# A change to a kernel

A Trainium2 kernel in raw Bass. Each change is traced through the code before it is run; then its result is given, and at the end why.

## The inputs

The reference program's inputs, by name, type and shape:

~~~text
L0_attn_x: float32 [1, 2048, 512]
L0_attn_W_DQ: float32 [128, 512]
L0_attn_W_UQ: float32 [2048, 128]
L0_attn_W_QR: float32 [1024, 128]
L0_attn_W_DKV: float32 [128, 512]
L0_attn_W_UK: float32 [2048, 128]
L0_attn_W_UV: float32 [2048, 128]
L0_attn_W_KR: float32 [64, 512]
L0_attn_W_O: float32 [512, 2048]
L0_ffn_weight: float32 [512, 512]
L0_ffn_lora_A: float32 [8, 16, 512]
L0_ffn_lora_B: float32 [8, 512, 16]
L0_ffn_router_w: float32 [8, 512]
~~~

## The kernel

This version passes the check below. Parts that the changes do not touch are left out, as marked.

~~~python
from contextlib import ExitStack
import concourse.bass as bass
from concourse import mybir
from concourse.alu_op_type import AluOpType as ALU
ACT = mybir.ActivationFunctionType
AX = mybir.AxisListType
F32 = mybir.dt.float32
F32R = mybir.dt.float32r
P = 128
SEQ = 2048
DIM = 512
KC = DIM // P
TILES = SEQ // P
HEADS = 16
LAT = 128
ROT = 64
HALF = ROT // 2
EXPERTS, RANK = 8, 16
# ... lines 19 to 21 left out
QK_SCALE = (P + ROT) ** -0.5
# ... lines 23 to 27 left out
GT = GROUP * P
# ... lines 29 to 35 left out
SMALL = C_Q - C_A
COUPLES = TILES // 2
CT = 2 * P
UNITS = 2 * COUPLES
UHEADS = HEADS // 2
HQ = UHEADS * CT
HW = HQ // 2
HH = UHEADS // 2
SK = 4 * P
SV = 2 * P
def since(eng, sem, count):
    if not isinstance(count, int) or count > 0:
# ... lines 48 to 78 stand in the diff
        def sb(name, shape, dt=F32):
            return ctx.enter_context(nc.sbuf_tensor(name, shape, dt))
        def ps(name, shape):
            return ctx.enter_context(nc.psum_tensor(name, shape, F32))
        def sem(name):
            return ctx.enter_context(nc.semaphore(name))
# ... lines 85 to 105 left out
        prod = [[w_stage[:, 2 * n + m // 2, (m % 2) * 512:(m % 2 + 1) * 512] for m in range(4)] for n in range(2)]
        rot_f = [x_all[:, 8 + 2 * n:10 + 2 * n, :] for n in range(2)]
        rot_hl = [x_all[:, 4 * n:4 * n + 4, :].bitcast(F32R).rearrange("p (w e) n -> p w e n", w=2) for n in range(2)]
# ... lines 109 to 138 left out
        turned = sem("turned")
# ... lines 140 to 165 left out
        block = ctx.enter_context(nc.Block())
# ... lines 167 to 218 left out
        def _(pool):
            nc.gpsimd.memset(ident[:, :], 0.0).then_inc(cleared, 1)
            nc.gpsimd.memset(keep.causal[:, :], P_MAX).then_inc(cleared, 1)
            nc.gpsimd.memset(eps[:, :], EPS).then_inc(constants, 1)
            for e in range(EXPERTS):
                nc.gpsimd.memset(order[:, e:e + 1], float(EXPERTS - e)).then_inc(constants, 1)
            for t in (keep.cos, keep.sin, raw(keep.cq_h[:, :]), raw(keep.cq_l[:, :])):
                nc.gpsimd.memset(t[:, SEQ:SEQ + CT], 0.0).then_inc(constants, 1)
            pool.wait_ge(cleared, 2)
            nc.gpsimd.affine_select(out=ident[:, :], in_=ident[:, :], compare_op=ALU.not_equal, fill=1.0,
                                    base=0, pattern=[[-1, P]], channel_multiplier=1).then_inc(constants, 1)
            nc.gpsimd.affine_select(out=keep.causal[:, :], in_=keep.causal[:, :], compare_op=ALU.is_ge, fill=0.0,
                                    base=0, pattern=[[1, CT]], channel_multiplier=-1).then_inc(constants, 1)
            nc.gpsimd.memset(keep.ones[:, :], 1.0).then_inc(constants, 1)
# ... lines 233 to 549 left out
FULL, CORNER, LATE = range(3)
class Unit:
    def __init__(self, couple, par, added):
        self.couple, self.par = couple, par
# ... lines 554 to 556 left out
        self.has_next = not (last and par == 1)
        self.has_second = not last
        self.next_couple = couple + par
def sweep(eng, pair):
    def two(t, unit, k, prev):
        pair(t, unit, k, 0, FULL, prev)
        pair(t + 1, unit, k + 1, 1, FULL, FULL)
    def units(m, before, added, prev):
        for par in range(2):
            unit = Unit(m, par, added + par * (4 * m + 2))
            t = before + par * (2 * m + 2)
            pair(t, unit, 2 * m, 0, CORNER, prev)
            pair(t + 1, unit, 2 * m + 1, 1, LATE, CORNER)
            prev = LATE
# ... lines 571 to 579 stand in the diff
    eng.reg_mov(done, 12)
    eng.reg_mov(adds, 16)
    with eng.Fori(2, COUPLES - 1) as m:
        units(m, eng.snap(done, min_val=12, max_val=PAIRS), eng.snap(adds, min_val=16, max_val=2 * PAIRS), FULL)
        eng.reg_add(done, done, 4 * m + 4)
        eng.reg_add(adds, adds, 8 * m + 4)
    before = PAIRS - 4 * COUPLES
    units(COUPLES - 1, before, 2 * before - 2 * (UNITS - 2), FULL)
# ... lines 588 to 594 stand in the diff
            return ctx.enter_context(nc.sbuf_tensor(name, shape, dt))
        def sem(name):
# ... lines 597 to 617 stand in the diff
        exp_done = sem("exp_done")
        clipped = sem("clipped")
        high_done = sem("high_done")
        begun = sem("begun")
        summed = sem("summed")
        split = sem("split")
        weighed = sem("weighed")
        out_read = sem("out_read")
# ... lines 626 to 632 left out
        passed = sem("passed")
        scattered = sem("scattered")
        first_scattered = sem("first_scattered")
        summed_up = sem("summed_up")
        sums_read = sem("sums_read")
# ... lines 638 to 648 stand in the diff
                eng.dma_start(raw(rot_hh[par][rows:rows + ROT, :]).rearrange("r (q n) -> r q n", q=4),
                               mine[:, 0, :, :].rearrange("a (q f) (e n) -> (f e) (a q) n", q=4, e=2)).then_inc(signal, 16)
            for c in range(2):
# ... lines 652 to 654 left out
        def _(sp):
            loads_before = sp.alloc_register("loads_before")
            def pair(t, unit, k, slot, kind, prev):
                loaded = 16 * t
                if not isinstance(t, int):
                    sp.reg_mov(loads_before, loaded)
                    loaded = sp.snap(loads_before, min_val=0, max_val=16 * PAIRS)
                since(sp, scored, 2 * (t - 1))
                since(sp, keys_in, loaded)
                sp.dma_start(raw(key_slot[slot][:, :]), one_of(keys, k)).then_inc(keys_in, 16)
# ... lines 665 to 675 stand in the diff
                for c in range(2):
                    rest = slice((1 - c) * ROT, (2 - c) * ROT)
                    nc.gpsimd.memset(chunks(raw(rot_l0[n][rest, :]))[:, :, c, :], 0.0).then_inc(zeroed, 1)
            def store(n):
                pool.wait_ge(out_read, 2 * n + 2)
                pool.dma_start(one_of(heads_out, n), head_rows[:, :]).then_inc(heads_stored, 16)
                pool.wait_ge(sums_read, n + 1)
                pool.dma_start(one_of(sums_out, n).rearrange("(q g) t -> q (g t)", g=2),
                               sums[0:P:32, :]).then_inc(sums_stored, 16)
            queries = pool.alloc_register("queries")
            pool.reg_mov(queries, 3)
            def during(n, par, first=False, has_next=True, has_second=True):
                if has_next:
                    since(pool, passed, 16 * n)
                    pool.wait_ge(q_scored, queries)
                    pool.reg_add(queries, queries, 2)
                    gather(pool, n + 1, 1 - par, scattered)
                if not first:
                    store(n - 1)
                if has_second:
                    pool.wait_ge(r_step, 4 * n + 4)
                    pool.dma_start(turned[bass.ds(n + 2, 1), :, :, :].rearrange("a w p n -> p (a w) n"),
                                   raw(rot_hl[:, :, :, :]).rearrange("p w e n -> p w (e n)")).then_inc(passed, 16)
            during(0, 0, first=True)
            during(1, 1)
# ... lines 701 to 716 stand in the diff
                tokens = bass.ds(couple * CT, CT)
                for h in range(HH):
                    head = heads * UHEADS + half * HH + h
# ... lines 720 to 722 left out
                    mm = pe.matmul(out, keep.absorb_l[:, w], keep.cq_h[:, tokens], start=False, stop=True)
                mm.then_inc(q_scored, 1)
            def rotary(couple, heads):
                tokens = bass.ds(couple * CT, CT)
                for n in range(4):
# ... lines 728 to 731 left out
                    mm = pe.matmul(out, keep.qr_l[:, w], keep.cq_h[:, tokens], start=False, stop=True)
                mm.then_inc(r_scored, 1)
            def sum_up(par, bank):
                for q in range(4):
                    mm = pe.matmul(bank[q * 32:(q + 1) * 32, :], keep.ones[:, :],
                                   total[par][:, q * 512:(q + 1) * 512], start=True, stop=True)
                mm.then_inc(summed_up, 1)
# ... lines 739 to 761 left out
            ROWS = (slice(0, ROT), slice(ROT, P))
# ... lines 763 to 816 left out
            def pair(t, unit, k, slot, kind, prev):
# ... lines 818 to 827 left out
                if kind == CORNER:
                    pe.wait_ge(q_split, 2 * n + 2)
                    pe.wait_ge(first_scattered, 16 * SPREADS)
# ... lines 831 to 836 stand in the diff
                    pe.wait_ge(values_in, 16 * t)
# ... lines 838 to 843 stand in the diff
                    if prev == CORNER:
                        since(pe, out_read, 2 * n)
                    weigh(t - 1, 1, 1 - slot, prev, kind == CORNER, n if prev == CORNER and unit.has_second else None)
                if kind == CORNER:
                    if prev is not None:
                        pe.wait_ge(summed, unit.added)
                        pe.wait_ge(out_read, 2 * n - 1)
                        sum_up(1 - par, out_ps[:, 0, :])
                    if unit.has_next:
# ... lines 853 to 858 stand in the diff
                    if unit.has_second:
                        since(pe, out_read, 2 * n)
                        rotary(unit.couple + 1, par)
# ... lines 862 to 874 stand in the diff
                act.wait_ge(q_scored, 2 * unit + half + 1)
                nc.scalar.copy(q_h[par][:, half * HW:(half + 1) * HW], score_ps[:, half, :]).then_inc(q_high, 1)
            def read_out(unit, half):
                if half == 0:
                    since(act, heads_stored, 16 * unit)
                nc.scalar.copy(head_rows[:, half * HW:(half + 1) * HW],
                               out_ps[:, 2 * half:2 * half + 2, :]).then_inc(out_read, 1)
            def read_sums(n, bank):
                act.wait_ge(summed_up, n + 1)
                since(act, sums_stored, 16 * n)
                nc.scalar.copy(sums[:, :], bank[:, 0:512]).then_inc(sums_read, 1)
            def pair(t, unit, k, slot, kind, prev):
                n, par = unit.n, unit.par
                width = HW // 2 if kind == LATE else HW
                def exponential(half):
# ... lines 890 to 895 left out
                    if kind == CORNER and prev is not None:
                        act.wait_ge(summed, unit.added + half - 1)
                    nc.scalar.activation(prob[half][:, 0:width], score_ps[:, half, 0:width], ACT.Exp,
                                         scale=QK_SCALE).then_inc(exp_done, 1)
                def high(half):
                    act.wait_ge(clipped, 2 * t + half + 1)
                    since(act, weighed, 2 * t + half - 1)
                    nc.scalar.copy(prob_h[half][:, 0:width], prob[half][:, 0:width]).then_inc(high_done, 1)
                def begin(half):
                    since(act, summed_up, n - 1)
                    act.wait_ge(clipped, 2 * t + half + 1)
                    nc.scalar.copy(total[par][:, half * HW:(half + 1) * HW], prob[half][:, :]).then_inc(begun, 1)
                if kind != CORNER:
# ... lines 909 to 914 stand in the diff
                    act.wait_ge(weighed, 2 * t - 1)
                    read_out(n - 1, 0)
# ... lines 917 to 920 left out
                if prev is not None:
                    read_sums(n - 1, out_ps[:, 0, :])
                    act.wait_ge(weighed, 2 * t)
                    read_out(n - 1, 1)
# ... lines 925 to 939 stand in the diff
                dve.wait_ge(q_high, 2 * unit + half + 1)
                cols = slice(half * HW, (half + 1) * HW)
                nc.vector.tensor_tensor(q_l[par][:, cols], score_ps[:, half, :], q_h[par][:, cols],
                                        ALU.subtract).then_inc(q_split, 1)
            def turn(n, couple):
                dve.wait_ge(r_scored, n + 1)
                tokens = bass.ds(couple * CT, CT)
                cos, sin = (w[:, tokens].unsqueeze(1).to_broadcast([P, 2, CT]) for w in (keep.cos, keep.sin))
                even, odd = (out_ps[:, 2 + eo, :].rearrange("p (g t) -> p g t", g=2) for eo in range(2))
                for out, rows, angle in zip(prod, (even, even, odd, odd), (cos, sin, sin, cos)):
                    nc.vector.tensor_tensor(out[:, :].rearrange("p (g t) -> p g t", g=2), rows, angle,
                                            ALU.mult).then_inc(r_read, 1)
# ... lines 952 to 985 left out
            def pair(t, unit, k, slot, kind, prev):
# ... lines 987 to 990 left out
                if prev == FULL:
                    dve.wait_ge(summed, unit.added - 2 if kind == CORNER else unit.added + 2 * k)
# ... lines 993 to 998 left out
                if kind == FULL:
                    dve.wait_ge(summed, unit.added + 2 * k + 1)
                if kind != CORNER:
                    add(t, par, 0, kind)
                low(t, 1, kind)
                if kind == CORNER:
# ... lines 1005 to 1010 stand in the diff
                    if kind == LATE and isinstance(unit.couple, int) and unit.couple == 0:
                        add_turned(n)
                        split_turned(n)
                    if kind == FULL and prev == LATE:
# ... lines 1015 to 1200 stand in the diff
                finish(2 * n, 0, n)
# ... lines 1202 to 1219 stand in the diff
            gates(TILES - 1, 1)
            finish(TILES - 2, 0, COUPLES - 1)
            finish(TILES - 1, 1, COUPLES - 1)
def program(nc, x, w_all, w_uq, w_uk, w_qr, lora_b, w_uv, w_o, cos, sin, out):
    keys = nc.dram_tensor("keys", [TILES, P, SK], F32, kind="Internal").ap()
    values = nc.dram_tensor("values", [TILES, P, SV], F32, kind="Internal").ap()
    linear = nc.dram_tensor("linear", [TILES, P, DIM], F32, kind="Internal").ap()
    heads_rows = nc.dram_tensor("heads_rows", [UNITS, P, HQ], F32, kind="Internal").ap()
    sums = nc.dram_tensor("sums_rows", [UNITS, UHEADS, CT], F32, kind="Internal").ap()
    inverses = nc.dram_tensor("inverses", [UNITS, UHEADS, CT], F32, kind="Internal").ap()
    turned = nc.dram_tensor("turned", [UNITS, 2, P, 1024], F32, kind="Internal").ap()
    with ExitStack() as ctx:
        with ExitStack() as first_phases:
# ... lines 1233 to 1240 stand in the diff
    x = L0_attn_x.reshape(SEQ, DIM)
    kr_even, kr_odd = L0_attn_W_KR[0::2], L0_attn_W_KR[1::2]
    w_all = np.concatenate([L0_ffn_weight, L0_ffn_lora_A.reshape(ER, DIM), L0_ffn_router_w, L0_attn_W_DKV,
# ... lines 1244 to 1256 left out
def kernel(**inputs):
# ... lines 1258 to 1262 left out
    args = [nc.dram_tensor(n, a.shape, mybir.dt.from_np(a.dtype), kind="ExternalInput").ap() for n, a in arrays.items()]
    args.append(nc.dram_tensor("out", (SEQ, DIM), F32, kind="ExternalOutput").ap())
    program(nc, *args)
    result = run_bass_kernel_spmd(nc, [arrays], core_ids=[0])
    return result.results[0]["out"].reshape(1, SEQ, DIM)
~~~

## The check

Each version is built for the chip and then run in the instruction-level simulator with its race detector on. The run must end, and the outputs must be finite and agree with the reference within bounds. A version can fail by a data race, a semaphore race, a deadlock, NaN or inf, wrong values, a read of memory that it has not written, or a refusal by the build. The simulator fills memory that was never written with NaN and refuses most reads of bytes that still belong to an earlier tile.

## Change 1, to the kernel above

~~~diff
--- before.py
+++ after.py
@@ -48,31 +48,37 @@
         eng.wait_ge(sem, count)
 def raw(ap):
     return ap.bitcast(F32)
+WO_FIRST = 13
+def homes(nc, ctx, side, words, sets):
+    made = []
+    for tensors in sets:
+        with ExitStack() as lent:
+            made.append([lent.enter_context(nc.sbuf_tensor(name, [P, width], dt, side=side)) for name, width, dt in tensors])
+    ctx.enter_context(nc.sbuf_tensor("home_of_" + sets[0][0][0], [P, words], F32, side=side))
+    return made
 class Persistent:
     def __init__(self, nc, ctx):
         def sb(name, shape, dt):
             return ctx.enter_context(nc.sbuf_tensor(name, shape, dt))
-        self.cos = sb("cos", [P, SEQ + CT], F32)
-        self.sin = sb("sin", [P, SEQ + CT], F32)
-        self.absorb_h = sb("absorb_h", [P, HQ], F32R)
-        self.absorb_l = sb("absorb_l", [P, HQ], F32R)
-        self.qr_h = sb("qr_h", [P, 2 * GT], F32R)
-        self.qr_l = sb("qr_l", [P, 2 * GT], F32R)
-        self.cq_h = sb("cq_h", [P, SEQ + CT], F32R)
-        self.cq_l = sb("cq_l", [P, SEQ + CT], F32R)
+        ((self.cos, self.sin, self.qr_h, self.qr_l), (self.wo_first,),
+         (self.rows_h, self.rows_l, self.scale, self.x_in)) = homes(nc, ctx, "left", 2 * (SEQ + CT) + 4 * GT, (
+            (("cos", SEQ + CT, F32), ("sin", SEQ + CT, F32), ("qr_h", 2 * GT, F32R), ("qr_l", 2 * GT, F32R)),
+            (("wo_first", WO_FIRST * DIM, F32),),
+            (("rows_h0", HQ, F32R), ("rows_l0", HQ, F32R), ("scale0", HQ, F32), ("x_in0", DIM, F32))))
+        ((self.absorb_h, self.absorb_l, self.cq_h, self.cq_l),
+         (self.merged_h, self.x_in1)) = homes(nc, ctx, "left", 2 * HQ + 2 * (SEQ + CT), (
+            (("absorb_h", HQ, F32R), ("absorb_l", HQ, F32R), ("cq_h", SEQ + CT, F32R), ("cq_l", SEQ + CT, F32R)),
+            (("merged_h", HEADS * DIM, F32R), ("x_in1", DIM, F32))))
         self.causal = sb("causal", [P, CT], F32)
         self.ones = sb("ones", [P, 32], F32)
 class Top:
     def __init__(self, nc, ctx):
         self.head_rows = ctx.enter_context(nc.sbuf_tensor("head_rows", [P, HQ], F32, side="right"))
         self.sums = ctx.enter_context(nc.sbuf_tensor("sums", [P, 512], F32, side="right"))
-        with ExitStack() as lent:
-            self.q_h, self.q_l, self.rot_hh, self.rot_l0 = (
-                lent.enter_context(nc.sbuf_tensor(name, [P, HQ], F32R, side="right"))
-                for name in ("q_h0", "q_l0", "rot_hh0", "rot_l0"))
-            self.total = lent.enter_context(nc.sbuf_tensor("total0", [P, HQ], F32, side="right"))
-        self.wo = ctx.enter_context(nc.sbuf_tensor("wo", [P, HEADS, DIM], F32, side="right"))
-        self.uv = ctx.enter_context(nc.sbuf_tensor("uv", [P, HEADS, LAT], F32, side="right"))
+        (self.q_h, self.q_l, self.rot_hh, self.rot_l0), (self.merged_l,) = homes(nc, ctx, "right", 4 * HQ, (
+            (("q_h0", HQ, F32R), ("q_l0", HQ, F32R), ("rot_hh0", HQ, F32R), ("rot_l00", HQ, F32R)),
+            (("merged_l", HEADS * DIM, F32R),)))
+        (self.total,), (self.rows,) = homes(nc, ctx, "right", HQ, ((("total0", HQ, F32),), (("rows0", HQ, F32),)))
 def prepare(nc, keep, x, w_all, w_uq, w_uk, w_qr, lora_b, cos, sin, keys, values, linear, turned_out):
     ctx = ExitStack()
     with ctx:
@@ -571,9 +577,12 @@
             if not (isinstance(m, int) and m == 0):
                 two(t + 2, unit, 0, LATE)
                 prev = FULL
+                closing = isinstance(m, int) and m == COUPLES - 1
                 if not (isinstance(m, int) and m == 1):
-                    with eng.Fori(1, m) as n:
+                    with eng.Fori(1, m - 1 if closing else m) as n:
                         two(t + 2 + 2 * n, unit, 2 * n, FULL)
+                if closing:
+                    two(t + 2 * m, unit, 2 * m - 2, FULL)
     units(0, 0, 0, None)
     units(1, 4, 4, LATE)
     done, adds = eng.alloc_register("pairs_done"), eng.alloc_register("adds_done")
@@ -588,7 +597,7 @@
 PAIRS = 2 * COUPLES * (COUPLES + 1)
 EARLY = UNITS - 2
 SPREADS = 4
-def attend(nc, keep, top, keys, values, turned, w_uv, w_o, heads_out, sums_out, inverses):
+def attend_and_combine(nc, keep, top, keys, values, turned, w_uv, w_o, heads_out, sums_out, inverses, x, linear, out):
     ctx = ExitStack()
     with ctx:
         def sb(name, shape, dt=F32):
@@ -597,21 +606,38 @@
             return ctx.enter_context(nc.semaphore(name))
         key_slot = [sb(f"key_slot{n}", [P, SK], F32R) for n in range(2)]
         value_slot = [sb(f"value_slot{n}", [P, SV], F32R) for n in range(2)]
-        q_h = [top.q_h, sb("q_h1", [P, HQ], F32R)]
-        q_l = [top.q_l, sb("q_l1", [P, HQ], F32R)]
-        rot_hh = [top.rot_hh, sb("rot_hh1", [P, HQ], F32R)]
-        rot_l0 = [top.rot_l0, sb("rot_l01", [P, HQ], F32R)]
+        (q_h1, q_l1, rot_hh1, rot_l01), (rows_h1, rows_l1, lin_in1, gate1, late_sums) = homes(nc, ctx, "left", 4 * HQ, (
+            (("q_h1", HQ, F32R), ("q_l1", HQ, F32R), ("rot_hh1", HQ, F32R), ("rot_l01", HQ, F32R)),
+            (("rows_h1", HQ, F32R), ("rows_l1", HQ, F32R), ("lin_in1", DIM, F32), ("gate1", DIM, F32), ("late_sums", CT, F32))))
+        q_h, q_l, rot_hh, rot_l0 = [top.q_h, q_h1], [top.q_l, q_l1], [top.rot_hh, rot_hh1], [top.rot_l0, rot_l01]
         prob = [sb(f"prob{n}", [P, HW]) for n in range(2)]
         prob_h = [sb(f"prob_h{n}", [P, HW], F32R) for n in range(2)]
         prob_l = [sb(f"prob_l{n}", [P, HW], F32R) for n in range(2)]
         total = [top.total, sb("total1", [P, HQ])]
         head_rows, sums = top.head_rows, top.sums
-        prod = [sb(f"prod{n}", [P, 512]) for n in range(4)]
-        rot_f = sb("rot_f", [P, 2, 512])
-        rot_hl = sb("rot_hl", [P, 2, 2, 512], F32R)
+        (*prod, rot_f, rot_hl), (wo_rest, uv_flat), (rows1, scale1, lin_in0, gate0) = homes(nc, ctx, "left", 10 * 512, (
+            (*((f"prod{n}", 512, F32) for n in range(4)), ("rot_f", 2 * 512, F32), ("rot_hl", 4 * 512, F32R)),
+            (("wo_rest", (HEADS - WO_FIRST) * DIM, F32), ("uv", HEADS * LAT, F32)),
+            (("rows1", HQ, F32), ("scale1", HQ, F32), ("lin_in0", DIM, F32), ("gate0", DIM, F32))))
+        rot_f = rot_f[:, :].rearrange("p (e n) -> p e n", e=2)
+        rot_hl = rot_hl[:, :].rearrange("p (w e n) -> p w e n", w=2, e=2)
         early_sums = sb("early_sums", [EARLY * UHEADS, CT])
         score_ps = ctx.enter_context(nc.psum_tensor("score_ps", [P, 2, HW], F32))
         out_ps = ctx.enter_context(nc.psum_tensor("out_ps", [P, 4, 512], F32))
+        def by_heads(ap, width):
+            return ap.rearrange("p (h n) -> p h n", n=width)
+        wo_parts = [by_heads(keep.wo_first[:, :], DIM), by_heads(wo_rest[:, :], DIM)]
+        wo = [wo_parts[h // WO_FIRST][:, h % WO_FIRST, :] for h in range(HEADS)]
+        uv = by_heads(uv_flat[:, :], LAT)
+        merged_h, merged_l = by_heads(keep.merged_h[:, :], DIM), by_heads(top.merged_l[:, :], DIM)
+        rows, scale, rows_h, rows_l = ([by_heads(ap[:, :], P) for ap in pair] for pair in (
+            (top.rows, rows1), (keep.scale, scale1), (keep.rows_h, rows_h1), (keep.rows_l, rows_l1)))
+        x_in, lin_in, gate = ([ap[:, :] for ap in pair] for pair in (
+            (keep.x_in, keep.x_in1), (lin_in0, lin_in1), (gate0, gate1)))
+        late_sums = late_sums[0:(UNITS - EARLY) * UHEADS, :]
+        result = [sb(f"result{n}", [P, DIM]) for n in range(2)]
+        merge_ps = [score_ps[:, b // 2, (b % 2) * DIM:(b % 2 + 1) * DIM] for b in range(4)]
+        sum_ps = [score_ps[:, par, 0:DIM] for par in range(2)]
         zeroed = sem("zeroed")
         keys_in, values_in = sem("keys_in"), sem("values_in")
         scored = sem("scored")
@@ -638,11 +664,33 @@
         weights_in = sem("weights_in")
         early_in, inverted, inverses_out = sem("early_in"), sem("inverted"), sem("inverses_out")
         heads_stored, sums_stored = sem("heads_stored"), sem("sums_stored")
+        last_stored = sem("last_stored")
+        late_in = sem("late_in")
+        merged = sem("merged")
+        merge_high = sem("merge_high")
+        merge_split = sem("merge_split")
+        rows_in = [sem(f"rows_in{n}") for n in range(2)]
+        scale_in = [sem(f"scale_in{n}") for n in range(2)]
+        scale_spread = [sem(f"scale_spread{n}") for n in range(2)]
+        gate_in = [sem(f"gate_in{n}") for n in range(2)]
+        scaled = sem("scaled")
+        rows_high = sem("rows_high")
+        rows_split = sem("rows_split")
+        sigmoid = sem("sigmoid")
+        gated = sem("gated")
+        projected = [sem(f"projected{n}") for n in range(2)]
+        times = [sem(f"times{n}") for n in range(2)]
+        finished = sem("finished")
+        stored = [sem(f"stored{n}") for n in range(2)]
         block = ctx.enter_context(nc.Block())
         def one_of(ap, n):
             return ap[bass.ds(n, 1), :, :].rearrange("a p n -> (a p) n")
         def chunks(ap):
             return ap.rearrange("r (h c n) -> r h c n", h=2, c=2)
+        x_tiles = x.rearrange("(t p) n -> t p n", p=P)
+        out_tiles = out.rearrange("(t p) n -> t p n", p=P)
+        def closes(unit, kind, k, before):
+            return not unit.has_next and kind == FULL and isinstance(k, int) and k == 2 * unit.couple - before
         def gather(eng, n, par, signal):
             mine = turned[bass.ds(n, 1), :, :, :]
             for rows in (0, ROT):
@@ -665,11 +713,67 @@
                 since(sp, weighed, 2 * (t - 1))
                 since(sp, values_in, loaded)
                 sp.dma_start(raw(value_slot[slot][:, :]), one_of(values, k)).then_inc(values_in, 16)
+                if not unit.has_next and kind == FULL and isinstance(k, int) and k == 1:
+                    sp.wait_ge(merge_split, HEADS)
+                    sp.wait_ge(summed_up, UNITS - 1)
+                    sp.wait_ge(heads_stored, 16 * (UNITS - 2))
+                    sp.wait_ge(inverses_out, 16)
+                    for par in range(2):
+                        load_rows(par, par)
+                        load_scale(par, par)
+                    load_rest(0, 0)
+            def load_rows(t, par):
+                since(sp, rows_split, 2 * (t - 1))
+                tokens = slice(par * P, (par + 1) * P)
+                for half in range(2):
+                    unit, heads = bass.ds(t - par + half, 1), slice(half * UHEADS, (half + 1) * UHEADS)
+                    sp.dma_start(rows[par][:, heads, :], heads_out[unit, :, :].rearrange(
+                        "a p (h t) -> (a p) h t", t=CT)[:, :, tokens]).then_inc(rows_in[par], 16)
+            def load_scale(t, par):
+                sp.dma_start(scale[par][0:1, :, :], inverses[bass.ds(t - par, 2), :, par * P:(par + 1) * P].rearrange(
+                    "u h t -> (u h) t").unsqueeze(0)).then_inc(scale_in[par], 16)
+            def load_rest(t, par):
+                since(sp, finished, t - 1)
+                sp.dma_start(x_in[par], one_of(x_tiles, t)).then_inc(gate_in[par], 16)
+                sp.dma_start(lin_in[par], one_of(linear, t)).then_inc(gate_in[par], 16)
+            def store(t, par):
+                sp.wait_ge(finished, t + 1)
+                sp.dma_start(one_of(out_tiles, t), result[par][:, :]).then_inc(stored[par], 16)
+            def tile(t, par):
+                load_rows(t + 2, par)
+                load_scale(t + 2, par)
+                load_rest(t + 2, par)
+                store(t, par)
             sweep(sp, pair)
+            load_rows(2, 0)
+            load_scale(2, 0)
+            sp.wait_ge(scored, 2 * PAIRS)
+            load_rest(1, 1)
+            load_rows(3, 1)
+            load_scale(3, 1)
+            sp.wait_ge(out_read, 2 * UNITS)
+            sp.dma_start(one_of(heads_out, UNITS - 1), head_rows[:, :]).then_inc(last_stored, 16)
+            sp.wait_ge(sums_read, UNITS)
+            sp.dma_start(sums_out[UNITS - 1].rearrange("(q g) t -> q (g t)", g=2), sums[0:P:32, :]).then_inc(last_stored, 16)
+            sp.wait_ge(sums_stored, 16 * (UNITS - 1))
             sp.wait_ge(heads_stored, 16 * (UNITS - 1))
-            sp.wait_ge(sums_stored, 16 * (UNITS - 1))
-            sp.wait_ge(weights_in, 32)
-            sp.wait_ge(inverses_out, 16)
+            sp.wait_ge(last_stored, 32)
+            sp.dma_start(late_sums, sums_out[EARLY:UNITS].rearrange("u h t -> (u h) t")).then_inc(late_in, 16)
+            for par in range(2):
+                load_rest(2 + par, par)
+                store(par, par)
+            sp.wait_ge(inverted, 2)
+            sp.dma_start(inverses[EARLY:UNITS].rearrange("u h t -> (u h) t"), late_sums).then_inc(inverses_out, 16)
+            with sp.Fori(1, COUPLES - 2) as n:
+                for par in range(2):
+                    tile(2 * n + par, par)
+            sp.wait_ge(inverses_out, 32)
+            for par in range(2):
+                tile(TILES - 4 + par, par)
+            for par in range(2):
+                store(TILES - 2 + par, par)
+            for par in range(2):
+                sp.wait_ge(stored[par], 16 * COUPLES)
         @block.gpsimd
         def _(pool):
             for n in range(2):
@@ -701,16 +805,41 @@
             with pool.Fori(1, COUPLES - 1) as m:
                 for par in range(2):
                     during(2 * m + par, par)
+            pool.wait_ge(passed, 16 * (UNITS - 2))
+            pool.dma_start(wo_parts[0], w_o[:, 0:WO_FIRST, :]).then_inc(weights_in, 16)
+            pool.dma_start(wo_parts[1], w_o[:, WO_FIRST:HEADS, :]).then_inc(weights_in, 16)
+            pool.dma_start(uv, w_uv.rearrange("p (h l) -> p h l", h=HEADS)).then_inc(weights_in, 16)
             during(UNITS - 2, 0, has_second=False)
             pool.wait_ge(sums_stored, 16 * EARLY)
             pool.dma_start(early_sums[:, :], sums_out[0:EARLY].rearrange("u h t -> (u h) t")).then_inc(early_in, 16)
-            pool.wait_ge(scored, 2 * (PAIRS - 2 * COUPLES) + 1)
-            pool.dma_start(top.wo[:, :, :], w_o).then_inc(weights_in, 16)
             during(UNITS - 1, 1, has_next=False, has_second=False)
-            pool.wait_ge(summed_up, UNITS - 1)
-            pool.dma_start(top.uv[:, :, :], w_uv.rearrange("p (h l) -> p h l", h=HEADS)).then_inc(weights_in, 16)
             pool.wait_ge(inverted, 1)
             pool.dma_start(inverses[0:EARLY].rearrange("u h t -> (u h) t"), early_sums[:, :]).then_inc(inverses_out, 16)
+            def spread(par):
+                nc.gpsimd.partition_broadcast(scale[par], scale[par][0:1, :, :], channels=P).then_inc(scale_spread[par], 1)
+            pool.wait_ge(scale_in[0], 16)
+            spread(0)
+            pool.wait_ge(rows_in[0], 32)
+            pool.wait_ge(scale_spread[0], 1)
+            for half in range(2):
+                heads = slice(half * UHEADS, (half + 1) * UHEADS)
+                nc.gpsimd.tensor_tensor(rows[0][:, heads, :], rows[0][:, heads, :], scale[0][:, heads, :],
+                                        ALU.mult).then_inc(scaled, 1)
+            pool.wait_ge(scale_in[1], 16)
+            spread(1)
+            for half in range(2):
+                heads = slice(half * UHEADS, (half + 1) * UHEADS)
+                pool.wait_ge(rows_high, half + 1)
+                nc.gpsimd.tensor_tensor(rows_l[0][:, heads, :], rows[0][:, heads, :], rows_h[0][:, heads, :],
+                                        ALU.subtract).then_inc(rows_split, 1)
+            loaded = [pool.alloc_register(f"loaded{n}") for n in range(2)]
+            for register in loaded:
+                pool.reg_mov(register, 32)
+            with pool.Fori(1, COUPLES):
+                for par in range(2):
+                    pool.wait_ge(scale_in[par], loaded[par])
+                    pool.reg_add(loaded[par], loaded[par], 16)
+                    spread(par)
         @block.tensor
         def _(pe):
             def latent(couple, heads, half):
@@ -831,6 +960,8 @@
                     since(pe, scattered, 16 * SPREADS * n)
                 if kind == LATE and unit.has_next:
                     pe.wait_ge(q_split, 2 * n + 3)
+                if kind == LATE and not unit.has_next:
+                    pe.wait_ge(merge_split, HEADS - 2)
                 since(pe, exp_done, 2 * t - 1)
                 scores(0, par, slot, kind)
                 if prev in (LATE, FULL):
@@ -838,6 +969,8 @@
                     weigh(t - 1, 0, 1 - slot, prev, kind == CORNER)
                 if kind == LATE and unit.has_next:
                     pe.wait_ge(q_split, 2 * n + 4)
+                if kind == LATE and not unit.has_next:
+                    pe.wait_ge(merge_split, HEADS)
                 since(pe, exp_done, 2 * t)
                 scores(1, par, slot, kind)
                 if prev is not None:
@@ -853,6 +986,13 @@
                         for half in range(2):
                             pe.wait_ge(exp_done, 2 * t + 1 + half)
                             latent(unit.next_couple, 1 - par, half)
+                    else:
+                        pe.wait_ge(weights_in, 48)
+                        for h in range(HEADS):
+                            if h % 2 == 0 and h < 4:
+                                pe.wait_ge(exp_done, 2 * t + 1 + h // 2)
+                            since(pe, merge_split, h - 3)
+                            pe.matmul(merge_ps[h % 4], uv[:, h, :], wo[h], start=True, stop=True).then_inc(merged, 1)
                     pe.wait_ge(values_in, 16 * (t + 1))
                     since(pe, sums_read, n)
                     weigh(t, 0, slot, CORNER, False)
@@ -862,13 +1002,29 @@
             latent(0, 0, 0)
             latent(0, 0, 1)
             pe.wait_ge(zeroed, 4)
+            def project(t, par):
+                for half in range(2):
+                    pe.wait_ge(rows_split, 2 * t + half + 1)
+                    for h in range(half * UHEADS, (half + 1) * UHEADS):
+                        pe.matmul(sum_ps[par], rows_h[par][:, h, :], merged_h[:, h, :], start=(h == 0), stop=False)
+                        pe.matmul(sum_ps[par], rows_h[par][:, h, :], merged_l[:, h, :], start=False, stop=False)
+                        mm = pe.matmul(sum_ps[par], rows_l[par][:, h, :], merged_h[:, h, :],
+                                       start=False, stop=(h == HEADS - 1))
+                mm.then_inc(projected[par], 1)
             sweep(pe, pair)
+            pe.wait_ge(exp_done, 2 * PAIRS - 1)
+            project(0, 0)
             pe.wait_ge(values_in, 16 * PAIRS)
             for half in range(2):
                 weigh(PAIRS - 1, half, 1, FULL, True)
+            pe.wait_ge(summed, 2 * (PAIRS - UNITS))
+            sum_up(1, score_ps[:, 0, DIM:2 * DIM])
             pe.wait_ge(exp_done, 2 * PAIRS)
-            pe.wait_ge(summed, 2 * (PAIRS - UNITS))
-            sum_up(1, score_ps[:, 0, 0:512])
+            project(1, 1)
+            with pe.Fori(1, COUPLES) as n:
+                for par in range(2):
+                    pe.wait_ge(times[par], n)
+                    project(2 * n + par, par)
         @block.scalar
         def _(act):
             def latent_high(unit, par, half):
@@ -909,6 +1065,8 @@
                     for half in range(2):
                         exponential(half)
                         high(half)
+                        if closes(unit, kind, k, 2):
+                            high_half(0, 0, half)
                     return
                 exponential(0)
                 if prev is not None:
@@ -925,15 +1083,42 @@
                 if unit.has_next:
                     latent_high(n + 1, 1 - par, 0)
                     latent_high(n + 1, 1 - par, 1)
+                else:
+                    for h in range(HEADS):
+                        act.wait_ge(merged, h + 1)
+                        nc.scalar.copy(merged_h[:, h, :], merge_ps[h % 4]).then_inc(merge_high, 1)
                 begin(1)
+            def high_half(t, par, half):
+                heads = slice(half * UHEADS, (half + 1) * UHEADS)
+                act.wait_ge(scaled, 2 * t + half + 1)
+                nc.scalar.copy(rows_h[par][:, heads, :], rows[par][:, heads, :]).then_inc(rows_high, 1)
+            def high_rows(t, par, n):
+                since(act, projected[par], n)
+                for half in range(2):
+                    high_half(t, par, half)
+            def gates(par, n):
+                act.wait_ge(gate_in[par], 32 * (n + 1))
+                since(act, times[par], n)
+                nc.scalar.activation(gate[par], lin_in[par], ACT.Sigmoid).then_inc(sigmoid, 1)
             gather(act, 0, 0, first_scattered)
             for half in range(2):
                 latent_high(0, 0, half)
             sweep(act, pair)
+            high_rows(1, 1, 0)
+            high_rows(2, 0, 1)
             for half in range(2):
                 act.wait_ge(weighed, 2 * PAIRS - 1 + half)
                 read_out(UNITS - 1, half)
-            read_sums(UNITS - 1, score_ps[:, 0, :])
+            read_sums(UNITS - 1, score_ps[:, 0, DIM:2 * DIM])
+            gates(0, 0)
+            gates(1, 0)
+            gates(0, 1)
+            high_rows(3, 1, 1)
+            gates(1, 1)
+            with act.Fori(2, COUPLES) as n:
+                for par in range(2):
+                    high_rows(2 * n + par, par, n)
+                    gates(par, n)
         @block.vector
         def _(dve):
             def latent_low(unit, par, half):
@@ -1005,6 +1190,13 @@
                     if unit.has_next:
                         latent_low(n + 1, 1 - par, 0)
                         latent_low(n + 1, 1 - par, 1)
+                    else:
+                        dve.wait_ge(early_in, 16)
+                        nc.vector.reciprocal(early_sums[:, :], early_sums[:, :]).then_inc(inverted, 1)
+                        for h in range(HEADS):
+                            dve.wait_ge(merge_high, h + 1)
+                            nc.vector.tensor_tensor(merged_l[:, h, :], merge_ps[h % 4], merged_h[:, h, :],
+                                                    ALU.subtract).then_inc(merge_split, 1)
                     if unit.has_second:
                         turn(n, unit.couple + 1)
                 if unit.has_second:
@@ -1015,186 +1207,33 @@
                         add_turned(n)
                     if kind == FULL and isinstance(k, int) and k == 1:
                         split_turned(n)
-                if not unit.has_next and kind == FULL and isinstance(k, int) and k == 1:
-                    dve.wait_ge(early_in, 16)
-                    nc.vector.reciprocal(early_sums[:, :], early_sums[:, :]).then_inc(inverted, 1)
             latent_low(0, 0, 0)
             latent_low(0, 0, 1)
             sweep(dve, pair)
             dve.wait_ge(summed, 2 * (PAIRS - UNITS) - 2)
             add(PAIRS - 1, 1, 1, FULL)
-def combine(nc, top, x, heads_in, sums_in, inverses, linear, out):
-    ctx = ExitStack()
-    with ctx:
-        def sb(name, shape, dt=F32):
-            return ctx.enter_context(nc.sbuf_tensor(name, shape, dt))
-        def sem(name):
-            return ctx.enter_context(nc.semaphore(name))
-        SCALED, SPLIT = (4, 7), (10, 13)
-        late_sums = sb("late_sums", [(UNITS - EARLY) * UHEADS, CT])
-        merged_h = sb("merged_h", [P, HEADS, DIM], F32R)
-        merged_l = sb("merged_l", [P, HEADS, DIM], F32R)
-        rows = [sb(f"rows{n}", [P, HEADS, P]) for n in range(2)]
-        scale = [sb(f"scale{n}", [P, HEADS, P]) for n in range(2)]
-        rows_h = [sb(f"rows_h{n}", [P, HEADS, P], F32R) for n in range(2)]
-        rows_l = [sb(f"rows_l{n}", [P, HEADS, P], F32R) for n in range(2)]
-        x_in = [sb(f"x_in{n}", [P, DIM]) for n in range(2)]
-        lin_in = [sb(f"lin_in{n}", [P, DIM]) for n in range(2)]
-        gate = [sb(f"gate{n}", [P, DIM]) for n in range(2)]
-        result = [sb(f"result{n}", [P, DIM]) for n in range(2)]
-        merge_ps = ctx.enter_context(nc.psum_tensor("merge_ps", [P, 4, DIM], F32))
-        sum_ps = ctx.enter_context(nc.psum_tensor("sum_ps", [P, 2, DIM], F32))
-        last_stored = sem("last_stored")
-        sums_loaded = sem("sums_loaded")
-        inverted = sem("inverted")
-        inverses_stored = sem("inverses_stored")
-        merged = sem("merged")
-        merge_high = sem("merge_high")
-        merge_split = sem("merge_split")
-        rows_in = [sem(f"rows_in{n}") for n in range(2)]
-        scale_in = [sem(f"scale_in{n}") for n in range(2)]
-        scale_spread = [sem(f"scale_spread{n}") for n in range(2)]
-        gate_in = [sem(f"gate_in{n}") for n in range(2)]
-        scaled = sem("scaled")
-        rows_high = sem("rows_high")
-        rows_split = sem("rows_split")
-        sigmoid = sem("sigmoid")
-        gated = sem("gated")
-        projected = [sem(f"projected{n}") for n in range(2)]
-        times = [sem(f"times{n}") for n in range(2)]
-        finished = sem("finished")
-        stored = [sem(f"stored{n}") for n in range(2)]
-        block = ctx.enter_context(nc.Block())
-        def tile_of(ap, t):
-            return ap[bass.ds(t, 1), :, :].rearrange("a p n -> (a p) n")
-        x_tiles = x.rearrange("(t p) n -> t p n", p=P)
-        out_tiles = out.rearrange("(t p) n -> t p n", p=P)
-        @block.sync
-        def _(sp):
-            def load_rows(t, par):
-                since(sp, rows_split, 2 * (t - 1))
-                tokens = slice(par * P, (par + 1) * P)
-                for half in range(2):
-                    unit, heads = bass.ds(t - par + half, 1), slice(half * UHEADS, (half + 1) * UHEADS)
-                    sp.dma_start(rows[par][:, heads, :], heads_in[unit, :, :].rearrange(
-                        "a p (h t) -> (a p) h t", t=CT)[:, :, tokens]).then_inc(rows_in[par], 16)
-            def load_scale(t, par):
-                sp.dma_start(scale[par][0:1, :, :], inverses[bass.ds(t - par, 2), :, par * P:(par + 1) * P].rearrange(
-                    "u h t -> (u h) t").unsqueeze(0)).then_inc(scale_in[par], 16)
-            def load_rest(t, par):
-                since(sp, finished, t - 1)
-                sp.dma_start(x_in[par][:, :], tile_of(x_tiles, t)).then_inc(gate_in[par], 16)
-                sp.dma_start(lin_in[par][:, :], tile_of(linear, t)).then_inc(gate_in[par], 16)
-            def store(t, par):
-                sp.wait_ge(finished, t + 1)
-                sp.dma_start(tile_of(out_tiles, t), result[par][:, :]).then_inc(stored[par], 16)
-            for par in range(2):
-                load_rows(par, par)
-                load_scale(par, par)
-                load_rest(par, par)
-            sp.dma_start(tile_of(heads_in, UNITS - 1), top.head_rows[:, :]).then_inc(last_stored, 16)
-            sp.dma_start(sums_in[UNITS - 1].rearrange("(q g) t -> q (g t)", g=2), top.sums[0:P:32, :]).then_inc(last_stored, 16)
-            sp.wait_ge(last_stored, 32)
-            sp.dma_start(late_sums[:, :], sums_in[EARLY:UNITS].rearrange("u h t -> (u h) t")).then_inc(sums_loaded, 16)
-            sp.wait_ge(inverted, 1)
-            sp.dma_start(inverses[EARLY:UNITS].rearrange("u h t -> (u h) t"), late_sums[:, :]).then_inc(inverses_stored, 16)
-            sp.wait_ge(inverses_stored, 16)
-            with sp.Fori(0, COUPLES - 1) as n:
-                for par in range(2):
-                    load_rows(2 * n + par + 2, par)
-                    load_scale(2 * n + par + 2, par)
-                    load_rest(2 * n + par + 2, par)
-                    store(2 * n + par, par)
-            for par in range(2):
-                store(TILES - 2 + par, par)
-            for par in range(2):
-                sp.wait_ge(stored[par], 16 * COUPLES)
-        @block.gpsimd
-        def _(pool):
-            loaded = [pool.alloc_register(f"loaded{n}") for n in range(2)]
-            for register in loaded:
-                pool.reg_mov(register, 16)
-            with pool.Fori(0, COUPLES):
-                for par in range(2):
-                    pool.wait_ge(scale_in[par], loaded[par])
-                    pool.reg_add(loaded[par], loaded[par], 16)
-                    nc.gpsimd.partition_broadcast(scale[par][:, :, :], scale[par][0:1, :, :], channels=P).then_inc(scale_spread[par], 1)
-        @block.tensor
-        def _(pe):
-            for h in range(HEADS):
-                since(pe, merge_split, h - 3)
-                pe.matmul(merge_ps[:, h % 4, :], top.uv[:, h, :], top.wo[:, h, :], start=True, stop=True).then_inc(merged, 1)
-            def couple(n, first=False):
-                for par in range(2):
-                    t = 2 * n + par
-                    since(pe, times[par], n)
-                    for half in range(2):
-                        pe.wait_ge(rows_split, 2 * t + half + 1)
-                        for h in range(half * UHEADS, (half + 1) * UHEADS):
-                            if first and par == 0:
-                                pe.wait_ge(merge_split, h + 1)
-                            pe.matmul(sum_ps[:, par, :], rows_h[par][:, h, :], merged_h[:, h, :], start=(h == 0), stop=False)
-                            pe.matmul(sum_ps[:, par, :], rows_h[par][:, h, :], merged_l[:, h, :], start=False, stop=False)
-                            mm = pe.matmul(sum_ps[:, par, :], rows_l[par][:, h, :], merged_h[:, h, :],
-                                           start=False, stop=(h == HEADS - 1))
-                    mm.then_inc(projected[par], 1)
-            couple(0, first=True)
-            with pe.Fori(1, COUPLES) as n:
-                couple(n)
-        @block.scalar
-        def _(act):
-            def high_half(t, par, half):
-                heads = slice(half * UHEADS, (half + 1) * UHEADS)
-                act.wait_ge(scaled, 2 * t + half + 1)
-                nc.scalar.copy(rows_h[par][:, heads, :], rows[par][:, heads, :]).then_inc(rows_high, 1)
-            def high_rows(t, par, n):
-                since(act, projected[par], n)
-                for half in range(2):
-                    high_half(t, par, half)
-            def gates(par, n):
-                act.wait_ge(gate_in[par], 32 * (n + 1))
-                since(act, times[par], n)
-                nc.scalar.activation(gate[par][:, :], lin_in[par][:, :], ACT.Sigmoid).then_inc(sigmoid, 1)
-            for h in range(HEADS):
-                if h - 2 in SCALED:
-                    high_half(0, 0, SCALED.index(h - 2))
-                act.wait_ge(merged, h + 1)
-                nc.scalar.copy(merged_h[:, h, :], merge_ps[:, h % 4, :]).then_inc(merge_high, 1)
-            gates(0, 0)
-            high_rows(1, 1, 0)
-            gates(1, 0)
-            with act.Fori(1, COUPLES) as n:
-                for par in range(2):
-                    high_rows(2 * n + par, par, n)
-                    gates(par, n)
-        @block.vector
-        def _(dve):
-            def scale_half(par, n, half):
-                heads = slice(half * UHEADS, (half + 1) * UHEADS)
-                dve.wait_ge(rows_in[par], 32 * (n + 1))
-                dve.wait_ge(scale_spread[par], n + 1)
-                nc.vector.tensor_tensor(rows[par][:, heads, :], rows[par][:, heads, :], scale[par][:, heads, :],
-                                        ALU.mult).then_inc(scaled, 1)
-            def split_half(t, par, half):
-                heads = slice(half * UHEADS, (half + 1) * UHEADS)
-                dve.wait_ge(rows_high, 2 * t + half + 1)
-                nc.vector.tensor_tensor(rows_l[par][:, heads, :], rows[par][:, heads, :], rows_h[par][:, heads, :],
-                                        ALU.subtract).then_inc(rows_split, 1)
             def scale_rows(t, par, n):
                 for half in range(2):
-                    scale_half(par, n, half)
+                    heads = slice(half * UHEADS, (half + 1) * UHEADS)
+                    dve.wait_ge(rows_in[par], 32 * (n + 1))
+                    dve.wait_ge(scale_spread[par], n + 1)
+                    nc.vector.tensor_tensor(rows[par][:, heads, :], rows[par][:, heads, :], scale[par][:, heads, :],
+                                            ALU.mult).then_inc(scaled, 1)
                 for half in range(2):
-                    split_half(t, par, half)
+                    heads = slice(half * UHEADS, (half + 1) * UHEADS)
+                    dve.wait_ge(rows_high, 2 * t + half + 1)
+                    nc.vector.tensor_tensor(rows_l[par][:, heads, :], rows[par][:, heads, :], rows_h[par][:, heads, :],
+                                            ALU.subtract).then_inc(rows_split, 1)
             def gates(t, par):
                 dve.wait_ge(sigmoid, t + 1)
-                nc.vector.tensor_tensor(gate[par][:, :], gate[par][:, :], lin_in[par][:, :], ALU.mult).then_inc(gated, 1)
+                nc.vector.tensor_tensor(gate[par], gate[par], lin_in[par], ALU.mult).then_inc(gated, 1)
             def finish(t, par, n):
                 dve.wait_ge(projected[par], n + 1)
                 dve.wait_ge(gated, t + 1)
                 since(dve, stored[par], 16 * n)
-                nc.vector.tensor_tensor(result[par][:, :], sum_ps[:, par, :], gate[par][:, :], ALU.mult).then_inc(times[par], 1)
+                nc.vector.tensor_tensor(result[par][:, :], sum_ps[par], gate[par], ALU.mult).then_inc(times[par], 1)
                 dve.wait_ge(times[par], n + 1)
-                nc.vector.tensor_tensor(result[par][:, :], result[par][:, :], x_in[par][:, :], ALU.add).then_inc(finished, 1)
+                nc.vector.tensor_tensor(result[par][:, :], result[par][:, :], x_in[par], ALU.add).then_inc(finished, 1)
             def couple(n):
                 scale_rows(2 * n + 1, 1, n)
                 gates(2 * n + 1, 1)
@@ -1202,18 +1241,15 @@
                 scale_rows(2 * n + 2, 0, n + 1)
                 gates(2 * n + 2, 0)
                 finish(2 * n + 1, 1, n)
-            for h in range(HEADS):
-                if h in SCALED:
-                    scale_half(0, 0, SCALED.index(h))
-                if h in SPLIT:
-                    split_half(0, 0, SPLIT.index(h))
-                dve.wait_ge(merge_high, h + 1)
-                nc.vector.tensor_tensor(merged_l[:, h, :], merge_ps[:, h % 4, :], merged_h[:, h, :],
-                                        ALU.subtract).then_inc(merge_split, 1)
+            scale_rows(1, 1, 0)
+            scale_rows(2, 0, 1)
             gates(0, 0)
-            dve.wait_ge(sums_loaded, 16)
-            nc.vector.reciprocal(late_sums[:, :], late_sums[:, :]).then_inc(inverted, 1)
-            couple(0)
+            gates(1, 1)
+            finish(0, 0, 0)
+            gates(2, 0)
+            finish(1, 1, 0)
+            dve.wait_ge(late_in, 16)
+            nc.vector.reciprocal(late_sums, late_sums).then_inc(inverted, 1)
             with dve.Fori(1, COUPLES - 1) as n:
                 couple(n)
             scale_rows(TILES - 1, 1, COUPLES - 1)
@@ -1233,8 +1269,7 @@
             keep = Persistent(nc, first_phases)
             prepare(nc, keep, x, w_all, w_uq, w_uk, w_qr, lora_b, cos, sin, keys, values, linear, turned)
             top = Top(nc, ctx)
-            attend(nc, keep, top, keys, values, turned, w_uv, w_o, heads_rows, sums, inverses)
-        combine(nc, top, x, heads_rows, sums, inverses, linear, out)
+            attend_and_combine(nc, keep, top, keys, values, turned, w_uv, w_o, heads_rows, sums, inverses, x, linear, out)
 def layout(L0_attn_x, L0_attn_W_DQ, L0_attn_W_UQ, L0_attn_W_QR, L0_attn_W_DKV, L0_attn_W_UK, L0_attn_W_UV,
            L0_attn_W_KR, L0_attn_W_O, L0_ffn_weight, L0_ffn_lora_A, L0_ffn_lora_B, L0_ffn_router_w):
     import numpy as np
~~~

### Trace

1. The diff, in order.
 - `homes` places name sets over one another; `Persistent`/`Top` put `wo_first`, `rows_h0`, `rows_l0`, `scale0`, `x_in0` over `cos`…`qr_l`. `merged_h`, `x_in1` go over absorb/`cq`, `merged_l` over the par 0 queries, `rows0` over `total0`.
 - `sweep`: the last couple gets a closing `two` outside the loop.
 - `attend_and_combine`: more homes, `result`, `merge_ps`/`sum_ps` inside `score_ps`, and combine's semaphores.
 - SP: early loads at k = 1, then loads and stores of tiles.
 - Pool: weights loaded earlier; it scales and splits tile 0 and does the broadcasts.
 - PE: merge in the last corner, `project`, sums in bank 1.
 - ACT and DVE: merge copies and splits, row work, gates; `combine` goes.

2. Sizes. HQ = 2048 words. `2 * GT` = 1024 (16 heads of 64). Cos home: 2*2304 + 2048 = 6656 words; `wo_first` 13*512 = 6656; third set 3*2048 + 512 = 6656. Absorb home: 4096 + 4608 = 8704; 8192 + 512 = 8704. `merged_l` 8192 = 4*HQ. q1 home 8192 against 5376. Prod home 5120: 1536 + 2048, then 4096 + 1024. Each set fits.

3. Space. Left words: 6656 + 8704 + 256 + 32 + slots 1536 + 8192 + prob 6144 + total1 2048 + 5120 + `early_sums` 256 + results 1024 = 39968. Right: 2048 + 512 + 8192 + 2048 = 12800. Sum 52768 words = 211072 bytes. The Trainium skill gives about 208 KiB usable, so about 1,700 bytes remain.

4. Sweep counts. PAIRS = 144, the last couple has m = 7, and unit 15 starts at t = 128. `Fori(1, 6)` covers k = 2..11, t = 132..141. Closing: `t + 2 * m` = 142, k = 12, 13. No pair is lost or repeated.

5. Does the weight load overwrite live cos, qr or prod? Pool waits `passed` 16*14. Its last increment is in `during(13)`, after `r_step` 56, and the DMA that reads `rot_hl` has completed. Units 14 and 15 have no second. `latent` for unit 15 reads absorb and `cq`, not this home. Closed.

6. Merge in the corner of unit 15. PE h = 0 waits `exp_done` 2t+1 (banks 0, 1), h = 2 waits 2t+2 (banks 2, 3), h = 4 waits `merge_split` 1. ACT reads after `merged` h+1, DVE after `merge_high` h+1, so no bank has two engines. LATE scores half 0 wait `merge_split` 14, covering h = 12, 13 in banks 0, 1; half 1 waits 16. `merged_l` covers q of unit 14, whose scores PE issued before the merge matmuls, and these complete in order.

7. Can that corner hang? DVE first waits `early_in`. Pool gets there after gather 15 (`q_scored` 31, from unit 14's corner) and `store(13)`, which needs nothing of unit 15. Before merging, ACT needs `weighed` 2t from pair t-1, which PE has given. Four ACT lines before that are left out; the diff leaves them unchanged. Nothing printed closes a cycle.

8. Early loads at t = 131, k = 1. SP waits `merge_split` 16, `summed_up` 15, `heads_stored` 224, `inverses_out` 16. `rows0` replaces `total0`, read by the sum of unit 14: covered by 15. Heads of units 0 and 1 are in DRAM. `inverses_out` needs `inverted` 1, from the corner already passed, and `store(14)`, also fed by that corner. Closed.

9. q1 home: `lin_in1` and `late_sums` load after `scored` 288. `rows_h1` is written by ACT only after its sweep, past the last scores; `rows_l1` follows `rows_high` 3. `x_in1` sits over the old `cq_l`, dead by then.

10. Tail banks: `project(0, 0)` uses bank 0 after `exp_done` 287; `sum_up` uses bank 1; `project(1, 1)` uses bank 2 after 288. Later trips wait `times`. SP loads: tiles 0..3 ahead, loop n = 1..5 loads 4..13, then 14 and 15. Registers start at 32 for the second spread. The first `finish` and late reciprocal also find their inputs: `load_rest(2, 0)` waits `finished` 1, and DVE's way to it, past `scale_rows(2, 0, 1)` and `gates(1, 1)`, needs of SP's loads only those issued before it.

11. `scaled` now has two incrementing engines: Pool gives 1, 2, DVE 3 onward. Can DVE come first? ACT waits `scaled` 1, 2 at pair 142 and only then does the high copies of pair 143, which DVE's sweep consumes before `scale_rows(1, 1, 0)`. Ordered.

12. `rows_split` also has two: Pool gives 1 and 2 for tile 0, after `pool.wait_ge(rows_high, half + 1)`; DVE gives 3, 4 in `scale_rows(1, 1, 0)`. What holds DVE's increment behind Pool's? DVE waits `rows_in[1]` 32 (early load), `scale_spread[1]` 1, and `rows_high` 3. Pool issues `spread(1)` before its subtractions, so that says nothing of them. `rows_high` 3 comes from ACT's `high_rows(1, 1, 0)`, with `since(act, projected[par], 0)` empty and `scaled` 3 from DVE. ACT's last pair waits on scores and on `weighed` 285 and 286 (pair 142), given before PE reaches `project(0, 0)`. Nothing waits for `rows_split` on this path.

13. Consequence: PE's `pe.wait_ge(rows_split, 1)` and 2 in `project(0, 0)`, and SP's `since(sp, rows_split, 2)` before overwriting `rows[0]`, guard Pool's work, yet DVE's increments for tile 1 can meet them. If Pool lags, PE reads `rows_l0` unwritten by Pool, and SP overwrites rows still being read. The Trainium skill says engines run unsynchronised and meet only through semaphores. In usual timing Pool has about one pair's time for two 1024-element subtractions, so values may come out right, but the order is not established.

14. `inverses_out` and `inverted` were also looked at: SP's late DMA follows its own wait for 16, and both reciprocals are on DVE. Ordered.

15. Weighing: space, aliases, banks and progress close. The open point is `rows_split`, raised by Pool and DVE with no order between them while PE and SP wait for 1 and 2. The data race is a consequence of that, so the forecast is a semaphore race on `rows_split`.

Verdict before the run: it fails with a semaphore race (chance of passing: 18 in 100).

### Result

The version failed with a semaphore race.

~~~text
SemaphoreRace: DVE (I-7916) increments semaphore 200:rows_split from 2 to 3 and is not ordered after PE (I-5520)'s wait for it >= 1, which can be met by Pool (I-2348) (incremented it to 1) and also by this update: on hardware the wait may pass after either.
~~~

## Trying a fix

Step 12 found it: DVE I-7916, raising rows_split from 2 to 3, is tile 1's first subtraction; PE I-5520 waits in `project(0, 0)` for Pool I-2348's 1. A repair can put DVE's increments behind both of Pool's; a wait before `scale_rows(1, 1, 0)` also covers SP's wait.

~~~diff
--- before.py
+++ after.py
@@ -1242,4 +1242,5 @@
                 gates(2 * n + 2, 0)
                 finish(2 * n + 1, 1, n)
+            dve.wait_ge(rows_split, 2)
             scale_rows(1, 1, 0)
             scale_rows(2, 0, 1)
~~~

Only Pool can meet DVE's new wait for 2, so DVE's 3 and later follow the increments that PE and SP count as 1 and 2. Pool needs early loads and ACT's high copies at pair 142, none of which needs DVE past its sweep, so no cycle arises. Counts and space stay. The same-shaped `scaled` is ordered through pair 143. The remaining risk is a second fault in the tail or in left-out lines, which the first stop hid. Chance of passing: 82 in 100.

The patched version stopped with an error in the simulator.

~~~text
RuntimeError: Attempt to update semaphore #182 inverses_out but it's being used by a software dma
~~~

### A second try, on top of the first

The first fault is gone and another that it hid now shows: SP's late DMA waits for `inverted` 2, which DVE raises after `scale_rows(1, 1, 0)`. The message refuses an update of semaphore #182 `inverses_out`, already used by a software DMA; it names no instruction. Pool's store of `inverses[0:EARLY]` raises it by 16 as a software DMA, and SP's store of `inverses[EARLY:UNITS]`, a hardware-generated one, raises the same semaphore towards 32. Change 1 merged the old `inverses_stored` into it. Ordering alone does not cure this: here the two kinds get separate semaphores, like `heads_stored` and `last_stored`. SP's store takes a new one, awaited at 16 before tiles 14 and 15 load. The other printed DMA semaphores are each raised by one kind.

~~~diff
--- before.py
+++ after.py
@@ -667,4 +667,5 @@
         last_stored = sem("last_stored")
         late_in = sem("late_in")
+        late_inverses_out = sem("late_inverses_out")
         merged = sem("merged")
         merge_high = sem("merge_high")
@@ -764,9 +765,9 @@
                 store(par, par)
             sp.wait_ge(inverted, 2)
-            sp.dma_start(inverses[EARLY:UNITS].rearrange("u h t -> (u h) t"), late_sums).then_inc(inverses_out, 16)
+            sp.dma_start(inverses[EARLY:UNITS].rearrange("u h t -> (u h) t"), late_sums).then_inc(late_inverses_out, 16)
             with sp.Fori(1, COUPLES - 2) as n:
                 for par in range(2):
                     tile(2 * n + par, par)
-            sp.wait_ge(inverses_out, 32)
+            sp.wait_ge(late_inverses_out, 16)
             for par in range(2):
                 tile(TILES - 4 + par, par)
~~~

`inverses_out` is now raised only by Pool's DMA and still awaited at 16 before the first scale load. The new semaphore is raised once by SP's DMA, so its 16 means that the late inverses have landed before tiles 14 and 15 load. One more semaphore is needed; the numbers in the messages, 182 and 200, lie below 256. SBUF does not grow. A fault later in the tile loops could still show. Chance of passing: 85 in 100.

The patched version passed the check.

The run confirms both edits together in the simulator; the patched version was not run on a chip. The wait cures the `rows_split` fault, and the separate semaphore removes the mixed use that the simulator refused. The wait stands before the tile 1 multiplications too, although only the subtractions raise `rows_split`, so their overlap with Pool's subtractions is given up. Pool's and SP's increments of `inverses_out` were already ordered by SP's own wait for 16 when the refusal came; no other order was tried.

## Why change 1 failed

The rule on waits for at least a count decides the first fault: an increment that the wait did not count is safe if ordered after the wait, or after the increments that it counted. The added wait supplies the second. Before the change DVE alone raised `rows_split`, so its own order kept tile 0's increments ahead of tile 1's.

The second fault has another rule, which the refusal shows: a semaphore in use by a software DMA may not be updated by SP's DMA. The Trainium skill's DMA page says that DMAs from GpSimd use software descriptor generation and those from SP hardware. Before the change `combine` had its own `inverses_stored` for SP's store. The run shows a refusal, not wrong data.

A chip could be harmed by the first fault. If Pool lags, PE can read `rows_l[0]` before it is written, and SP's `load_rows(2, 0)` can overwrite `rows[0]` while Pool reads it. That schedule was not run.

The trace in hindsight. Step 12 decided the first result, and it holds. Step 14 holds as far as it goes: the increments of `inverses_out` are ordered. It asked only about order, though, and missed that Pool and SP raise that semaphore by different kinds of DMA, which stopped the second run. Step 15, which left `rows_split` as the only open point, was therefore wrong in that. Step 3's total, step 7's ACT order and step 11's claim that DVE's sweep consumes ACT's high copies rest partly on left-out lines. The patched version passed, which supports the space and progress findings in the simulator.

To carry over. When the first item of a pipeline moves to another engine that increments the same counting semaphore, check each wait on it: every increment that the wait does not count must be ordered after the wait or after the increments that it counted. An order after earlier work of the new engine alone does not give that. For a semaphore shared by DMAs, check also that software and hardware DMAs do not both raise it; order alone does not settle that.
